# A change to a kernel

A Trainium2 kernel in Tile. Each change is traced through the code before it is run; then its result is given, and at the end why.

## The inputs

From the reference program:

~~~python
kernel_name = 'mk_conv_seq_d2_conv_nhwc256_1bb9ec'
~~~

The reference program's inputs, by name, type and shape:

~~~text
x: float32 [4, 64, 64, 256]
L0_conv_Wq: float32 [256, 32]
L0_conv_bq: float32 [32]
L0_conv_Wk: float32 [256, 32]
L0_conv_bk: float32 [32]
L0_conv_Wv: float32 [256, 256]
L0_conv_bv: float32 [256]
L0_conv_gamma: float32 []
L1_conv_w_perc: float32 [768, 1, 3, 3]
L1_conv_b_perc: float32 [768]
L1_conv_w_up1: float32 [512, 768, 1, 1]
L1_conv_b_up1: float32 [512]
L1_conv_w_up2: float32 [256, 512, 1, 1]
L1_conv_b_up2: float32 [256]
L1_conv_w_qkv: float32 [768, 256]
L1_conv_b_qkv: float32 [768]
~~~

## The kernel

This version passes the check below. Parts that the changes do not touch are left out, as marked.

~~~python
from contextlib import ExitStack
from itertools import chain
import concourse.bass as bass
import concourse.tile as tile
from concourse import mybir
from concourse.masks import make_identity
from concourse._compat import with_exitstack
F32 = mybir.dt.float32
AF = mybir.ActivationFunctionType
ALU = mybir.AluOpType
AX = mybir.AxisListType
PSUM = bass.MemoryType.PSUM
P = 128
B, H, W, C = 4, 64, 64, 256
N = H * W
CQK = C // 8
CH = C // P
HP, WP = H + 2, W + 2
NB = 512
RB = NB // W
NBLK = N // NB
NT = N // P
TPB = NB // P
TAPS = 9
KR, KW = 4, W // 2
HALO = KR // 2
QR, QW = KR + 2, KW + 1
UP = KR // 2 + 1
MULT = 3
NPC = MULT * CH
HID = 2 * C
NHC = HID // P
NEG = -1.0e30
GRP = P // CQK
NG = NT // GRP
NSLOT = B * NBLK
WATCH_MAX = 1.0e22
LAG_PERC, LAG_HID, LAG_ATT = 2, 3, 5
# ... lines 39 to 58 left out
):
    nc = tc.nc
    const = ctx.enter_context(tc.tile_pool(name="const", bufs=1))
    def loaded(src, name, shape=None, queue=None):
        t = const.tile(list(shape or src.shape), F32, tag=name, name=name)
        (queue or nc.sync).dma_start(out=t, in_=src)
        return t
    ones = const.tile([P, P], F32, tag="ones", name="ones")
    watched = const.tile([P, NB], F32, tag="watched", name="watched")
    bad = const.tile([P, 1], mybir.dt.int32, tag="bad", name="bad")
    def unshifted():
        fctx = ExitStack()
        pool = fctx.enter_context(tc.tile_pool(name="fast", bufs=1))
        psum = fctx.enter_context(tc.tile_pool(name="fastp", bufs=1, space=PSUM))
        def tile_of(shape, tag, name, bufs=1):
            return pool.tile(shape, F32, tag=tag, name=name, bufs=bufs)
        def bank(tag, name):
            return psum.tile([P, NB], F32, tag=tag, name=name, bufs=2)
        turns = ["m"]
        def job_bank(name):
            turns.append(turns.pop(0))
            return bank("m", name) if turns[-1] == "m" else turns[-1]
        xp = pool.tile([P, CH, HP * WP], F32, tag="xp", name="xp")
        xv = xp.rearrange("p c (h w) -> p c h w", w=WP)
        def renew(slot, cs=slice(0, CH)):
            b, g = divmod(slot, NBLK)
            at = slice((1 + g * RB) * WP, (1 + (g + 1) * RB) * WP)
            nc.sync.dma_start(out=xp[:, cs, at], in_=x[b, :, cs, at])
        wqk = pool.tile([P, CH, 2, CQK], F32, tag="wqk", name="wqk")
        nc.scalar.dma_start(out=wqk, in_=w_qk)
# ... lines 89 to 94 left out
        bqk2 = pool.tile([P, 1], F32, tag="bqk2", name="bqk2")
# ... lines 96 to 100 left out
        renew(3)
        nc.gpsimd.memset(ones, 1.0)
        nc.gpsimd.memset(watched, 0.0)
        for c in range(CH):
            nc.gpsimd.memset(xp[:, c, 0:WP], 0.0)
            nc.gpsimd.memset(xp[:, c, (HP - 1) * WP :], 0.0)
        near = pool.tile([P, 2, QR, QW], F32, tag="near", name="near")
# ... lines 108 to 120 left out
        ident = pool.tile([P, P], F32, tag="ident", name="ident")
        make_identity(nc, ident)
        def watch(values):
            nc.gpsimd.tensor_tensor(watched, watched, values, ALU.add)
        queries, keys, values, staged = {}, {}, {}, {}
# ... lines 126 to 152 left out
        def project_qk(s):
# ... lines 154 to 161 left out
            st = tile_of([P, NB], "st", f"st_{s}")
# ... lines 163 to 169 left out
            for r in range(2):
# ... lines 171 to 178 left out
                if s + r:
                    nc.sync.dma_start(
                        out=packed[:, bass.ts(s + r, NB)], in_=st[at : at + CQK, :]
                    )
        def project_v(s, pair, tag="m"):
            xc = staged[s]
            if pair == 0:
                values[s] = tile_of([P, TPB, C], "v", f"v_{s}", NBLK + 1)
            ps = bank(tag, f"v_{s}_{pair}")
            for i in range(2):
                for kin in range(CH):
                    nc.tensor.matmul(
                        ps[:, i * C : (i + 1) * C],
                        lhsT=xc[:, kin, bass.ts(2 * pair + i, P)], rhs=wv[:, kin, :],
                        start=(kin == 0), stop=(kin == CH - 1),
                    )
            nc.vector.tensor_tensor(
                values[s][:, 2 * pair : 2 * pair + 2, :],
                ps.rearrange("p (t c) -> p t c", c=C),
                bv.unsqueeze(1).to_broadcast([P, 2, C]),
                ALU.add,
            )
        def projections(s):
            pair = [lambda: project_qk(s)] if s % 2 == 0 else []
            return pair + [lambda: project_v(s, 0), lambda: project_v(s, 1)]
        def spread_queries(s):
            queries[s] = tile_of([P, NB], "qa", f"qa_{s}", 2)
            for j in range(GRP):
                nc.sync.dma_start(
                    out=queries[s][j * CQK : (j + 1) * CQK, :],
                    in_=packed[:, bass.ts(s, NB)],
                )
        energies, weights, sums, accs = {}, {}, {}, {}
        def energy(s, G):
            e = psum.tile([P, GRP, NB], F32, tag="e", name=f"e_{s}_{G}", bufs=1)
            key = keys[s - s % NBLK + G]
            for j in range(GRP):
                rows = slice(j * CQK, (j + 1) * CQK)
                nc.tensor.matmul(
                    e[:, j, :], lhsT=key[rows, :], rhs=queries[s][rows, :],
                    start=True, stop=True,
                )
            energies[s, G] = e
        def weight(s, G, half):
            p = tile_of([P, 2, NB], "p", f"p_{s}_{G}_{half}", 3)
            nc.scalar.activation(p, energies[s, G][:, 2 * half : 2 * half + 2, :], AF.Exp)
            weights[s, G, half] = p
        def product(s, G, half):
            p = weights[s, G, half]
            first = G == 0 and half == 0
            if first:
                accs[s] = [bank("acc", f"acc_{s}_{c}") for c in range(CH)]
            v = values[s - s % NBLK + G]
            for i in range(2):
# ... lines 233 to 238 left out
        def add_up(s, G, half):
            p = weights[s, G, half]
            if G == 0 and half == 0:
                sums[s] = tile_of([P, 2, NB], "den", f"den_{s}")
                nc.vector.tensor_copy(sums[s], p)
                return
            den = sums[s]
            nc.vector.tensor_tensor(den, den, p, ALU.add)
            if G == NG - 1 and half == 1:
                nc.vector.tensor_tensor(den[:, 0, :], den[:, 0, :], den[:, 1, :], ALU.add)
        def finish(s, parts=((0, RB),)):
            g = s % NBLK
            den, acc = sums.pop(s), accs.pop(s)
            dps = bank("m", f"dps_{s}")
            nc.tensor.matmul(dps, lhsT=ones, rhs=den[:, 0, :], start=True, stop=True)
            rden = tile_of([P, NB], "rden", f"rden_{s}", 2)
            os = [tile_of([P, NB], "o", f"o_{s}_{c}", 3) for c in range(CH)]
            for r0, r1 in parts:
                n = slice(r0 * W, r1 * W)
                nc.vector.reciprocal(rden[:, n], dps[:, n])
                for c, o in enumerate(os):
                    nc.vector.scalar_tensor_tensor(
                        o[:, n], acc[c][:, n], gam[:, 0:1], rden[:, n], ALU.mult, ALU.mult
                    )
                for c, o in enumerate(os):
                    dst = xv[:, c, 1 + g * RB + r0 : 1 + g * RB + r1, 1 : 1 + W]
                    nc.vector.tensor_tensor(
                        dst, o[:, n].rearrange("p (h w) -> p h w", w=W), dst, ALU.add
                    )
                if r1 == RB:
                    watch(den[:, 0, :])
                    watch(rden)
                    for o in os:
                        watch(o)
                yield
        percs, hids, hs = {}, {}, {}
        NPERC = NPC + 3
        def spare(name):
            return tile_of([P, TPB, C], "v", name, NBLK + 1).rearrange(
                "p (a t) c -> p a (t c)", a=2
            )
        def perceive(s, parts):
            g = s % NBLK
            ahead = s >= NSLOT - LAG_PERC
            percs.setdefault(s, {})
            def begin(i):
                if not ahead:
                    perc = tile_of([P, NB], "perc", f"perc_{s}_{i}", NPERC)
                else:
                    if i % 2 == 0:
                        percs[s, i] = spare(f"perc_{s}_{i}")
                    perc = percs[s, i - i % 2][:, i % 2, :]
                percs[s][i] = perc
                tap_of(i, 0, 0, RB)
            def tap_of(i, tap, r0, r1):
                half, j = divmod(i, MULT)
                dy, dx = divmod(tap, 3)
                acc = percs[s][i].rearrange("p (h w) -> p h w", w=W)[:, r0:r1, :]
                win = xv[:, half, g * RB + dy + r0 : g * RB + dy + r1, dx : dx + W]
                wt = wperc[:, half, j, tap : tap + 1]
                if tap == 0:
                    nc.scalar.activation(
                        acc, win, AF.Identity, bias=bperc[:, half, j : j + 1], scale=wt
                    )
                else:
                    nc.vector.scalar_tensor_tensor(acc, win, wt, acc, ALU.mult, ALU.add)
            for i, taps, r0, r1 in parts:
                if taps[0] == 0:
                    if i not in percs[s]:
                        begin(i)
                    if ahead and i + 1 < NPC:
                        begin(i + 1)
                for tap in taps:
                    if tap > 0:
                        tap_of(i, tap, r0, r1)
                        yield
        whole = [(i, range(TAPS), 0, RB) for i in range(NPC)]
        LOW = TAPS - 3
# ... lines 317 to 320 left out
        lower = [(i, range(LOW, TAPS), RB - 1, RB) for i in range(NPC)]
        def hidden(s, d):
            if d == 0:
                hids[s] = tile_of([P, NHC, NB], "hid", f"hid_{s}")
            ps = job_bank(f"hid_{s}_{d}")
            for i in range(NPC):
                nc.tensor.matmul(
                    ps, lhsT=wup1[:, i, bass.ts(d, P)], rhs=percs[s][i],
                    start=(i == 0), stop=(i == NPC - 1),
                )
            nc.scalar.activation(hids[s][:, d, :], ps, AF.Gelu, bias=bup1[:, d : d + 1])
        def below(s):
            hs[s] = tile_of([P, CH, 2, HALO + RB, KW], "h", f"h_{s}", 3)
            if s == 0:
                nc.vector.memset(hs[s][:, :, :, :HALO, :], 0.0)
            else:
                nc.scalar.copy(hs[s][:, :, :, :HALO, :], hs[s - 1][:, :, :, RB:, :])
            if s == NSLOT:
                nc.vector.memset(hs[s][:, :, :, HALO : 2 * HALO, :], 0.0)
        def pixels(s, c):
            return hs[s][:, c, :, HALO:, :].rearrange("p a h w -> p h a w")
        def update(s, c):
            g = s % NBLK
            if c == 0:
                below(s)
            ps = job_bank(f"dx_{s}_{c}")
            for d in range(NHC):
                nc.tensor.matmul(
# ... lines 349 to 351 left out
            for half in range(2):
                cols = slice(half * KW, (half + 1) * KW)
                nc.vector.scalar_tensor_tensor(
# ... lines 355 to 357 left out
                    xv[:, c, 1 + g * RB : 1 + (g + 1) * RB, 1 + cols.start : 1 + cols.stop],
                    ALU.add, ALU.add,
                )
        guides, lvs, near_ws, lsums, lrdens, pads, spares, results = [], {}, {}, {}, {}, {}, {}, {}
        wg = pool.tile([P, CH, C], F32, tag="wg", name="wg")
        small = pool.tile([P, 2 * CH + 1], F32, tag="small", name="small")
        bg, wc, bc = small[:, :CH], small[:, CH : 2 * CH], small[0:1, 2 * CH :]
        def combine_steps():
            names, ws, turned = ("wq", "wk"), [], []
            for i, name in enumerate(names):
                w = tile_of([P, CH, C], "perc", f"{name}_in", NPERC)
                nc.sync.dma_start(out=w, in_=w_qkv[:, :, i * C : (i + 1) * C])
                ws.append(w)
            yield
            for name, w in zip(names, ws):
                t = tile_of([P, CH, C], "perc", f"{name}_turned", NPERC)
                ps = job_bank(f"{name}_turning")
                for d in range(CH):
                    for kin in range(CH):
# ... lines 377 to 380 left out
                nc.vector.tensor_copy(t, ps.rearrange("p (d c) -> p d c", c=C))
                turned.append(t)
                yield
            wq, wk = turned
            ps = job_bank("wg")
# ... lines 386 to 410 left out
            nc.vector.tensor_copy(small[:, : 2 * CH], ps[:, : 2 * CH])
            nc.vector.tensor_scalar(bc, ps[0:1, 4:5], -(C**-0.5), None, ALU.mult)
            yield
        def guide(s, i):
            if s == 0 and i == 0:
                guides.append(tile_of([P, CH, UP + RB, W], "lq", "lq"))
                nc.vector.memset(guides[0][:, :, :UP, :], 0.0)
            elif i == 0:
                nc.scalar.copy(guides[0][:, :, :UP, :], guides[0][:, :, RB:, :])
            ps = job_bank(f"g_{s}_{i}")
            for kin in range(CH):
                nc.tensor.matmul(
# ... lines 423 to 425 left out
            nc.scalar.activation(
                guides[0][:, i, UP:, :].rearrange("p h w -> p (h w)"), ps, AF.Identity,
                bias=bg[:, i : i + 1],
            )
        def border(s):
            g = s % NBLK
            ps = job_bank(f"c_{s}")
            row = {0: 0, NBLK - 1: RB - 1}.get(g)
            n_side = 2 * RB
            parts = [
                (slice(half * RB, (half + 1) * RB), lambda h, half=half: h[:, :, half, half * (KW - 1)])
                for half in range(2)
            ]
            if row is not None:
                parts.append((slice(n_side, n_side + W), lambda h: h[:, row]))
            for to, of in parts:
                for kin in range(CH):
                    nc.tensor.matmul(
                        ps[0:1, to], lhsT=wc[:, kin : kin + 1], rhs=of(pixels(s, kin)),
                        start=(kin == 0), stop=(kin == CH - 1),
                    )
            n = parts[-1][0].stop
            if s < NSLOT - 1:
                pad = tile_of([1, 2 * RB + W], "pad", f"pad_{s}")
            else:
                pads["last"] = tile_of([P, NB], "st", f"pad_{s}")
                nc.gpsimd.memset(pads["last"], 0.0)
                pad = pads["last"][0:1, : 2 * RB + W]
            nc.scalar.activation(pad[:, :n], ps[0:1, :n], AF.Exp, bias=bc, scale=-(C**-0.5))
            nc.gpsimd.tensor_scalar(pad[:, :n], pad[:, :n], 3.0, None, ALU.mult)
            pads[s] = pad
            if s == NSLOT - 1:
                ends = both(pad)[1][:, 0 : W : W - 1]
                nc.gpsimd.tensor_scalar(ends, ends, 2.0 / 3.0, None, ALU.mult)
        def keys_of(s, t, half, kin):
            return hs[s][:, kin, half, t * KR : (t + 1) * KR, :].rearrange("p h w -> p (h w)")
        def local_values(s, t):
            ps = job_bank(f"lv_{s}_{t}")
            for half in range(2):
                for kin in range(CH):
# ... lines 466 to 468 left out
                        start=(kin == 0), stop=(kin == CH - 1),
                    )
            for half in range(2):
                if s < NSLOT:
                    lvs[s, t, half] = tile_of([P, C], "lv", f"lv_{s}_{t}_{half}", 8)
                else:
                    if not half:
                        pair = spare(f"lv_{s}")
                    lvs[s, t, half] = pair[:, half, :C]
                lv = lvs[s, t, half]
                nc.vector.tensor_tensor(lv, ps[:, half * C : (half + 1) * C], blv, ALU.add)
                if s >= NSLOT - 1:
                    square = tile_of([P, 2, NB], "den", f"lv_{s}_{t}_{half}_2")[:, 0, :C]
                    nc.gpsimd.tensor_tensor(square, lv, lv, ALU.mult)
                    nc.gpsimd.tensor_tensor(watched[:, :C], watched[:, :C], square, ALU.add)
        def pieces(s):
            return (
                ((s, 0), slice(0, 3), slice(3, 6)),
                ((s, 1), slice(1, 7), slice(0, 6)),
                ((s + 1, 0), slice(5, 8), slice(0, 3)),
            )
        def columns(half):
            return slice(half * (KW - 1), half * (KW - 1) + QW)
        def scores(s, half):
            g = s % NBLK
            ps = job_bank(f"s_{s}_{half}")
            tiles, rows, top = (2, QR, 0) if s < NSLOT else (1, UP, RB)
            n = tiles * rows * QW
            for t in range(tiles):
                for kin in range(CH):
                    nc.tensor.matmul(
                        ps[:, t * QR * QW : t * QR * QW + rows * QW].rearrange(
                            "p (h w) -> p h w", w=QW
                        ),
                        lhsT=keys_of(s, t, half, kin),
                        rhs=guides[0][:, kin, top + t * KR : top + t * KR + rows, columns(half)],
                        start=(kin == 0), stop=(kin == CH - 1),
                    )
            if s < NSLOT - 1:
                p = tile_of([P, 2 * QR * QW], f"lp{half}", f"lp_{s}_{half}", 2)
            else:
                if not half:
                    spares[s] = spare(f"lp_{s}")
                p = spares[s][:, half, : 2 * QR * QW]
            near_ws[s, half] = p.rearrange("p (t h w) -> p t h w", t=2, w=QW)
            nc.scalar.activation(p[:, :n], ps[:, :n], AF.Exp, scale=C**-0.5)
            engine = nc.vector if s >= NSLOT - 2 else nc.gpsimd
            pv = p[:, :n].rearrange("p (t n) -> p t n", t=tiles)
            mask = near[:, half, :rows, :].rearrange("p h w -> p (h w)")
            engine.tensor_tensor(
                pv, pv, mask.unsqueeze(1).to_broadcast([P, tiles, rows * QW]), ALU.mult
            )
            if g == 0:
                nc.gpsimd.memset(p[P // 2 :, : UP * QW], 0.0)
                if s < NSLOT:
                    nc.gpsimd.memset(p[: P // 2, UP * QW : QR * QW], 0.0)
            if s >= NSLOT - 1:
                nc.gpsimd.tensor_tensor(watched[:, :n], watched[:, :n], p[:, :n], ALU.add)
        def both(pad):
            side, line = pad[:, : 2 * RB], pad[:, 2 * RB : 2 * RB + W]
            return side.rearrange("p (w h) -> p h w", w=2), line
        def local_sum(s):
            g = s % NBLK
            t = tile_of([P, NB], "lsum", f"lsum_{s}")
            tv = t.rearrange("p (h w) -> p h w", w=W)
            engine = nc.vector if s >= NSLOT - 2 else nc.gpsimd
            engine.memset(t, 0.0)
            for half in range(2):
                for (block, t_), rows, of in pieces(s):
                    to = tv[:, rows, columns(half)]
                    engine.tensor_tensor(to, to, near_ws[block, half][:, t_, of, :], ALU.add)
            one = t[0:1, :].rearrange("p (h w) -> p h w", w=W)
            side, line = both(pads.pop(s))
            edge = one[:, :, 0 : W : W - 1]
            nc.gpsimd.tensor_tensor(edge, edge, side, ALU.add)
            for at, row in ((0, 0), (NBLK - 1, RB - 1)):
                if g == at:
                    ends = line[:, 0 : W : W - 1]
                    nc.gpsimd.tensor_scalar(ends, ends, 2.0 / 3.0, None, ALU.mult)
                    nc.gpsimd.tensor_tensor(one[:, row, :], one[:, row, :], line, ALU.add)
            watch(t)
            lsums[s] = t
        def local_denominator(s):
            ps = job_bank(f"ld_{s}")
            if s < NSLOT - 1:
                nc.tensor.matmul(ps, lhsT=ones, rhs=lsums.pop(s), start=True, stop=True)
            else:
                pv = ps.rearrange("p (h w) -> p h w", w=W)
                side, line = both(pads["last"])
                todo = [
                    (pv[:, rows, columns(half)], near_ws[block, half][:, t, of, :])
                    for half in range(2) for (block, t), rows, of in pieces(s)
                ]
                todo += [(pv[:, :, 0 : W : W - 1], side), (pv[:, RB - 1, :], line)]
                for i, (to, p) in enumerate(todo):
                    nc.tensor.matmul(
                        to, lhsT=ones, rhs=p, start=(i == 0), stop=(i == len(todo) - 1),
                        skip_group_check=True,
                    )
            lrdens[s] = tile_of([P, NB], "rden", f"lrden_{s}", 2)
            nc.vector.reciprocal(lrdens[s], ps)
            watch(lrdens[s])
        def local_product(s, c):
            b, g = divmod(s, NBLK)
            ps = job_bank(f"lo_{s}_{c}")
            pv = ps.rearrange("p (h w) -> p h w", w=W)
            todo = [(half, *piece) for half in range(2) for piece in pieces(s)]
            for i, (half, (block, t), rows, of) in enumerate(todo):
                nc.tensor.matmul(
                    pv[:, rows, columns(half)],
                    lhsT=lvs[block, t, half][:, bass.ts(c, P)],
                    rhs=near_ws[block, half][:, t, of, :],
                    start=(i == 0), stop=(i == len(todo) - 1), skip_group_check=True,
                )
            o = tile_of([P, NB], "o", f"lo_{s}_{c}", 3)
            nc.vector.tensor_tensor(o, ps, lrdens[s], ALU.mult)
            if s < NSLOT - 1:
                watch(o)
            engine, res = nc.gpsimd, o
            if s >= NSLOT - 2:
                if c == 0:
                    results[s] = tile_of([P, CH, NB], "xc", f"res_{s}", 2)
                engine, res = nc.vector, results[s][:, c, :]
            ov, rv = (t.rearrange("p (h a w) -> p h a w", a=2, w=KW) for t in (o, res))
            engine.tensor_tensor(rv, ov, pixels(s, c), ALU.add)
            nc.sync.dma_start(out=out[b, :, c, bass.ts(g, NB)], in_=res)
        def job(f, s, *args, n=NSLOT):
            return [lambda: f(s, *args)] if 0 <= s < n else []
        fetch(0)
        fetch(1)
        project_v(0, 0, "acc")
        project_qk(0)
        project_v(0, 1, "acc")
        for i in range(4, NBLK):
            renew(i)
# ... lines 604 to 614 left out
        wlv = pool.tile([P, CH, C], F32, tag="wlv", name="wlv")
        combine = combine_steps()
        def early(s):
            fetch(s)
            fetch(s + 1)
            project_qk(s)
# ... lines 621 to 623 left out
        for slot in range(NSLOT):
# ... lines 625 to 664 left out
            for point in range(points):
# ... lines 666 to 684 left out
                while stepped < min(n_steps, -(-(point + 1) * n_steps // (points - 2))):
                    next(conv, None)
                    stepped += 1
                if slot == 0 and point == NG:
                    next(combine)
                    blqk = loaded(b_lqk, "blqk")
                    wperc = loaded(w_perc, "wperc")
# ... lines 692 to 703 left out
            for _ in conv:
                pass
            if slot < NSLOT - 1:
                next(finish(slot))
        spread = psum.tile([P, GRP, NB], F32, tag="e", name="spread", bufs=1)
        turns[:] = [spread[:, 0], spread[:, 1], "m", spread[:, 2], spread[:, 3], "m"]
        last = NSLOT - 1
        conv = perceive(last, whole)
        def run(*jobs):
            for f, s, *args, steps in jobs:
                f(s, *args)
                for _ in range(steps):
                    next(conv, None)
        finishing = finish(last, ((0, 1), (1, RB)))
        next(finishing)
        run((guide, last - 2, 0, 0), (guide, last - 2, 1, 0))
        for _ in perceive(last - 1, lower):
            pass
        next(finishing)
        run(
            (scores, last - 2, 0, 1), (scores, last - 2, 1, 1), (local_sum, last - 3, 0),
            (hidden, last - 1, 0, 6), (hidden, last - 1, 1, 6), (local_denominator, last - 3, 0),
            (hidden, last - 1, 2, 6), (local_product, last - 3, 0, 1), (hidden, last - 1, 3, 6),
            (local_product, last - 3, 1, 1), (border, last - 2, 0), (update, last - 1, 0, 4),
            (update, last - 1, 1, 4), (local_values, last - 1, 0, 2), (guide, last - 1, 0, 2),
            (local_values, last - 1, 1, 2), (guide, last - 1, 1, 2), (scores, last - 1, 0, 2),
            (scores, last - 1, 1, 2), (local_sum, last - 2, 0),
        )
        for _ in conv:
            pass
        run(
            (hidden, last, 0, 0), (hidden, last, 1, 0), (local_denominator, last - 2, 0),
            (hidden, last, 2, 0), (local_product, last - 2, 0, 0), (hidden, last, 3, 0),
            (local_product, last - 2, 1, 0), (border, last - 1, 0), (update, last, 0, 0),
            (update, last, 1, 0), (below, NSLOT, 0), (local_values, last, 0, 0),
            (guide, last, 0, 0), (local_values, last, 1, 0), (guide, last, 1, 0),
            (local_values, NSLOT, 0, 0), (border, last, 0),
            (scores, last, 0, 0), (scores, last, 1, 0), (local_sum, last - 1, 0),
            (scores, NSLOT, 0, 0), (scores, NSLOT, 1, 0), (local_denominator, last - 1, 0),
            (local_product, last - 1, 0, 0), (local_product, last - 1, 1, 0),
            (local_denominator, last, 0), (local_product, last, 0, 0), (local_product, last, 1, 0),
        )
        good = tile_of([P, 3], "good", "good")
        nc.vector.tensor_reduce(good[:, 0:1], watched, axis=AX.X, op=ALU.add)
        nc.vector.tensor_scalar(good[:, 1:2], good[:, 0:1], -WATCH_MAX, None, ALU.is_ge)
        nc.vector.scalar_tensor_tensor(
            good[:, 2:3], good[:, 0:1], WATCH_MAX, good[:, 1:2], ALU.is_le, ALU.mult
        )
        ps = bank("m", "good_sum")
        nc.tensor.matmul(ps[:, :1], lhsT=ones, rhs=good[:, 2:3], start=True, stop=True)
        nc.vector.tensor_scalar(bad, ps[:, :1], P - 0.5, None, ALU.is_lt)
        fctx.close()
        return wv, bv, gam, wperc, bperc, wup1, bup1, wup2, bup2, blqk, blv
    def shifted():
        sctx = ExitStack()
        own = sctx.enter_context(tc.tile_pool(name="own", bufs=1))
        xpool = sctx.enter_context(tc.tile_pool(name="x", bufs=2))
        ps_acc = sctx.enter_context(tc.tile_pool(name="ps_acc", bufs=4, space=PSUM))
        ps_e = sctx.enter_context(tc.tile_pool(name="ps_e", bufs=2, space=PSUM))
        ps_m = sctx.enter_context(tc.tile_pool(name="ps_m", bufs=2, space=PSUM))
        def bank(pool, tag, name):
            return pool.tile([P, NB], F32, tag=tag, name=name)
        def load_x(b):
            t = xpool.tile([P, CH, HP * WP], F32, tag="xp", name=f"xps_{b}")
            nc.sync.dma_start(out=t, in_=x[b])
            return t
        wqk = own.tile([P, CH, 2, CQK], F32, tag="wqk", name="wqk")
        nc.scalar.dma_start(out=wqk, in_=w_qk)
        wqkv = own.tile([P, CH, 3 * C], F32, tag="wqkv", name="wqkv")
        nc.scalar.dma_start(out=wqkv, in_=w_qkv)
        bqk = own.tile([CQK, 2], F32, tag="bqk", name="bqk")
        nc.scalar.dma_start(out=bqk, in_=b_qk)
        ident = own.tile([P, P], F32, tag="ident", name="ident")
        make_identity(nc, ident)
        zrow = own.tile([P, WP], F32, tag="zrow", name="zrow")
        nc.gpsimd.memset(zrow, 0.0)
        mask = own.tile([P, 4, WP], F32, tag="mask", name="mask")
        nc.gpsimd.memset(mask, 0.0)
        for half in range(2):
# ... lines 783 to 792 left out
        def layer0_shifted(b, xp, pool, ppool):
            xv = xp.rearrange("p c (h w) -> p c h w", w=WP)
            def tokens(kin, row, rows):
                return xv[:, kin, 1 + row : 1 + row + rows, 1 : 1 + W]
            qa = pool.tile([CQK + 1, N], F32, tag="qa", name=f"qas_{b}")
            ka = pool.tile([CQK + 1, N], F32, tag="ka", name=f"kas_{b}")
            v = pool.tile([P, NT, C], F32, tag="v", name=f"vs_{b}")
            nc.gpsimd.memset(ka[CQK : CQK + 1, :], 1.0)
            for g in range(NBLK):
                cols = bass.ts(g, NB)
                xc = ppool.tile([P, CH, NB], F32, tag="xc", name=f"xcs_{b}_{g}", bufs=2)
# ... lines 804 to 834 left out
            def max_step(g, step):
                i, chunk = divmod(step, NBLK)
                if step == 0:
                    maxes[g] = ppool.tile(
# ... lines 839 to 848 left out
            def max_end(g):
                nmx = ppool.tile([P, TPB], F32, tag="nmx", name=f"nmxs_{b}_{g}", bufs=2)
                nc.vector.reduce_max(nmx, maxes.pop(g), axis=AX.X, negate=True)
                ps = bank(ps_m, "m", f"mrows_{b}_{g}")
                for i in range(TPB):
                    nc.tensor.transpose(ps[:1, bass.ts(i, P)], nmx[:, i : i + 1], ident)
                nc.scalar.copy(qa[CQK : CQK + 1, bass.ts(g, NB)], ps[:1, :])
# ... lines 856 to 858 left out
            for g in range(NBLK):
                acc = [bank(ps_acc, "acc", f"accs_{b}_{g}_{c}") for c in range(CH)]
                den = ppool.tile([P, NB], F32, tag="den", name=f"dens_{b}_{g}", bufs=2)
                for m in range(NT):
# ... lines 863 to 867 left out
                    p = ppool.tile([P, NB], F32, tag="p", name=f"ps_{b}_{g}_{m}", bufs=4)
# ... lines 869 to 884 left out
                rden = ppool.tile([P, NB], F32, tag="rden", name=f"rdens_{b}_{g}", bufs=1)
                nc.vector.reciprocal(rden, dps)
                for c in range(CH):
                    o = ppool.tile([P, NB], F32, tag="o", name=f"os_{b}_{g}_{c}", bufs=2)
# ... lines 889 to 895 left out
        def layer1_shifted(b, xp, pool):
            xv = xp.rearrange("p c (h w) -> p c h w", w=WP)
            hs, qs, ks, vbs, vas = {}, {}, {}, {}, {}
            def pointwise(k):
                perc = pool.tile([P, NPC, NB], F32, tag="perc", name=f"percs_{b}_{k}", bufs=2)
# ... lines 901 to 915 left out
                hid = pool.tile([P, NHC, NB], F32, tag="hid", name=f"hids_{b}_{k}", bufs=2)
# ... lines 917 to 924 left out
                h = pool.tile([P, CH, NB], F32, tag="h", name=f"hs_{b}_{k}", bufs=3)
# ... lines 926 to 940 left out
            def project(k):
                h = hs[k]
                q = pool.tile([P, CH, NB], F32, tag="q", name=f"qs_{b}_{k}", bufs=2)
                kk = pool.tile([P, CH, RB, WP], F32, tag="k", name=f"ks_{b}_{k}", bufs=3)
# ... lines 945 to 959 left out
                vb = pool.tile([P, TPB, C], F32, tag="vb", name=f"vbs_{b}_{k}", bufs=3)
# ... lines 961 to 977 left out
            def outer_values(k):
                va = pool.tile([P, TPB, C], F32, tag="va", name=f"vas_{b}_{k}", bufs=1)
# ... lines 980 to 991 left out
            def local_attention(k):
                va, vb, q = outer_values(k), vbs[k], qs[k]
                oT = [bank(ps_acc, "acc", f"oTs_{b}_{k}_{c}") for c in range(CH)]
                for t in range(TPB):
# ... lines 996 to 1012 left out
                    sm = pool.tile([P, 4 * WP], F32, tag="sm", name=f"sms_{b}_{k}_{t}", bufs=2)
# ... lines 1014 to 1017 left out
                    nmx = pool.tile([P, 1], F32, tag="nm1", name=f"nm1s_{b}_{k}_{t}", bufs=2)
                    nc.vector.reduce_max(nmx, sm, axis=AX.X, negate=True)
                    pe = pool.tile([P, 4, WP], F32, tag="pe", name=f"pes_{b}_{k}_{t}", bufs=2)
                    den = pool.tile([P, 1], F32, tag="den1", name=f"den1s_{b}_{k}_{t}", bufs=2)
# ... lines 1022 to 1024 left out
                    rden = pool.tile([P, 1], F32, tag="rd1", name=f"rd1s_{b}_{k}_{t}", bufs=2)
                    nc.vector.reciprocal(rden, den)
                    pn = pool.tile([P, 4, W], F32, tag="pn", name=f"pns_{b}_{k}_{t}", bufs=2)
# ... lines 1028 to 1035 left out
                    pTs = pool.tile([P, 2, P], F32, tag="pTs", name=f"pTss_{b}_{k}_{t}", bufs=2)
# ... lines 1037 to 1044 left out
                o = pool.tile([P, CH, NB], F32, tag="o1", name=f"o1s_{b}_{k}", bufs=2)
# ... lines 1046 to 1055 left out
        for b in range(B):
# ... lines 1057 to 1059 left out
            with tc.tile_pool(name=f"l0_{b}", bufs=1) as pool, tc.tile_pool(
# ... lines 1061 to 1063 left out
            with tc.tile_pool(name=f"l1_{b}", bufs=2) as pool:
# ... lines 1065 to 1070 left out
def kernel(**inputs):
# ... lines 1072 to 1075 left out
    def on_partitions(w):
        return w.reshape(-1, P, *w.shape[1:]).swapaxes(0, 1)
# ... lines 1078 to 1099 left out
    for name, v in laid.items():
        v = np.ascontiguousarray(v)
        arrays[f"in_{name}"] = v
        args.append(
            nc.dram_tensor(f"in_{name}", v.shape, mybir.dt.from_np(v.dtype), kind="ExternalInput").ap()
        )
    args.append(nc.dram_tensor("out_0", (B, P, CH, N), F32, kind="ExternalOutput").ap())
# ... lines 1107 to 1112 left out
~~~

## The check

Each version is built for the chip and then run in the instruction-level simulator with its race detector on. The run must end, and the outputs must be finite and agree with the reference within bounds. A version can fail by a data race, a semaphore race, a deadlock, NaN or inf, wrong values, a read of memory that it has not written, or a refusal by the build. The simulator fills memory that was never written with NaN and refuses most reads of bytes that still belong to an earlier tile. Tile gives a tile its slot at its first write; tiles of one tag take their slots in the order in which the code first writes them, while other ready work may be reordered; a deadlock over slots is found when the kernel is built.

## Change 1, to the kernel above

~~~diff
--- before.py
+++ after.py
@@ -70,6 +70,8 @@
         fctx = ExitStack()
         pool = fctx.enter_context(tc.tile_pool(name="fast", bufs=1))
         psum = fctx.enter_context(tc.tile_pool(name="fastp", bufs=1, space=PSUM))
+        ectx = ExitStack()
+        epsum = ectx.enter_context(tc.tile_pool(name="faste", bufs=1, space=PSUM))
         def tile_of(shape, tag, name, bufs=1):
             return pool.tile(shape, F32, tag=tag, name=name, bufs=bufs)
         def bank(tag, name):
@@ -77,7 +79,7 @@
         turns = ["m"]
         def job_bank(name):
             turns.append(turns.pop(0))
-            return bank("m", name) if turns[-1] == "m" else turns[-1]
+            return bank("m", name) if turns[-1] == "m" else turns[-1](name)
         xp = pool.tile([P, CH, HP * WP], F32, tag="xp", name="xp")
         xv = xp.rearrange("p c (h w) -> p c h w", w=WP)
         def renew(slot, cs=slice(0, CH)):
@@ -210,7 +212,7 @@
                 )
         energies, weights, sums, accs = {}, {}, {}, {}
         def energy(s, G):
-            e = psum.tile([P, GRP, NB], F32, tag="e", name=f"e_{s}_{G}", bufs=1)
+            e = epsum.tile([P, GRP, NB], F32, tag="e", name=f"e_{s}_{G}", bufs=1)
             key = keys[s - s % NBLK + G]
             for j in range(GRP):
                 rows = slice(j * CQK, (j + 1) * CQK)
@@ -265,12 +267,15 @@
                     nc.vector.tensor_tensor(
                         dst, o[:, n].rearrange("p (h w) -> p h w", w=W), dst, ALU.add
                     )
-                if r1 == RB:
-                    watch(den[:, 0, :])
-                    watch(rden)
-                    for o in os:
-                        watch(o)
+                if r1 < RB:
+                    yield
+            watch(den[:, 0, :])
+            if len(parts) > 1:
                 yield
+            watch(rden)
+            for o in os:
+                watch(o)
+            yield
         percs, hids, hs = {}, {}, {}
         NPERC = NPC + 3
         def spare(name):
@@ -358,7 +363,7 @@
                     xv[:, c, 1 + g * RB : 1 + (g + 1) * RB, 1 + cols.start : 1 + cols.stop],
                     ALU.add, ALU.add,
                 )
-        guides, lvs, near_ws, lsums, lrdens, pads, spares, results = [], {}, {}, {}, {}, {}, {}, {}
+        guides, lvs, near_ws, lsums, lrdens, late, results, totals = [], {}, {}, {}, {}, {}, {}, {}
         wg = pool.tile([P, CH, C], F32, tag="wg", name="wg")
         small = pool.tile([P, 2 * CH + 1], F32, tag="small", name="small")
         bg, wc, bc = small[:, :CH], small[:, CH : 2 * CH], small[0:1, 2 * CH :]
@@ -427,10 +432,16 @@
                 guides[0][:, i, UP:, :].rearrange("p h w -> p (h w)"), ps, AF.Identity,
                 bias=bg[:, i : i + 1],
             )
+        pad = pool.tile([P, 2 * RB + W], F32, tag="pad", name="pad")
+        nc.vector.memset(pad, 0.0)
+        pad_side = pad[:, : 2 * RB].rearrange("p (w h) -> p h w", w=2)
+        pad_line = pad[:, 2 * RB :]
+        DIRECT = NSLOT - LAG_HID - 1
+        def edge_row(s):
+            return {0: 0, NBLK - 1: RB - 1}.get(s % NBLK)
         def border(s):
-            g = s % NBLK
             ps = job_bank(f"c_{s}")
-            row = {0: 0, NBLK - 1: RB - 1}.get(g)
+            row = edge_row(s)
             n_side = 2 * RB
             parts = [
                 (slice(half * RB, (half + 1) * RB), lambda h, half=half: h[:, :, half, half * (KW - 1)])
@@ -445,17 +456,11 @@
                         start=(kin == 0), stop=(kin == CH - 1),
                     )
             n = parts[-1][0].stop
-            if s < NSLOT - 1:
-                pad = tile_of([1, 2 * RB + W], "pad", f"pad_{s}")
-            else:
-                pads["last"] = tile_of([P, NB], "st", f"pad_{s}")
-                nc.gpsimd.memset(pads["last"], 0.0)
-                pad = pads["last"][0:1, : 2 * RB + W]
-            nc.scalar.activation(pad[:, :n], ps[0:1, :n], AF.Exp, bias=bc, scale=-(C**-0.5))
-            nc.gpsimd.tensor_scalar(pad[:, :n], pad[:, :n], 3.0, None, ALU.mult)
-            pads[s] = pad
-            if s == NSLOT - 1:
-                ends = both(pad)[1][:, 0 : W : W - 1]
+            one = pad[0:1, :]
+            nc.scalar.activation(one[:, :n], ps[0:1, :n], AF.Exp, bias=bc, scale=-(C**-0.5))
+            nc.gpsimd.tensor_scalar(one[:, :n], one[:, :n], 3.0, None, ALU.mult)
+            if row is not None:
+                ends = one[:, n_side : n : W - 1]
                 nc.gpsimd.tensor_scalar(ends, ends, 2.0 / 3.0, None, ALU.mult)
         def keys_of(s, t, half, kin):
             return hs[s][:, kin, half, t * KR : (t + 1) * KR, :].rearrange("p h w -> p (h w)")
@@ -469,12 +474,12 @@
                         start=(kin == 0), stop=(kin == CH - 1),
                     )
             for half in range(2):
-                if s < NSLOT:
+                if s < NSLOT - 2:
                     lvs[s, t, half] = tile_of([P, C], "lv", f"lv_{s}_{t}_{half}", 8)
                 else:
                     if not half:
-                        pair = spare(f"lv_{s}")
-                    lvs[s, t, half] = pair[:, half, :C]
+                        late[s, t] = tile_of([P, NB], "perc", f"lv_{s}_{t}", NPERC)
+                    lvs[s, t, half] = late[s, t][:, half * C : (half + 1) * C]
                 lv = lvs[s, t, half]
                 nc.vector.tensor_tensor(lv, ps[:, half * C : (half + 1) * C], blv, ALU.add)
                 if s >= NSLOT - 1:
@@ -504,13 +509,17 @@
                         rhs=guides[0][:, kin, top + t * KR : top + t * KR + rows, columns(half)],
                         start=(kin == 0), stop=(kin == CH - 1),
                     )
-            if s < NSLOT - 1:
+            if s < NSLOT - 2:
                 p = tile_of([P, 2 * QR * QW], f"lp{half}", f"lp_{s}_{half}", 2)
             else:
-                if not half:
-                    spares[s] = spare(f"lp_{s}")
-                p = spares[s][:, half, : 2 * QR * QW]
-            near_ws[s, half] = p.rearrange("p (t h w) -> p t h w", t=2, w=QW)
+                if s < NSLOT:
+                    late[s] = tile_of([P, NB], "perc", f"lp_{s}_{half}", NPERC)
+                elif not half:
+                    late[s] = tile_of([P, NB], "lsum", f"lp_{s}")
+                p = late[s][:, : 2 * QR * QW]
+                if s == NSLOT:
+                    p = late[s][:, half * C : half * C + QR * QW]
+            near_ws[s, half] = p.rearrange("p (t h w) -> p t h w", h=QR, w=QW)
             nc.scalar.activation(p[:, :n], ps[:, :n], AF.Exp, scale=C**-0.5)
             engine = nc.vector if s >= NSLOT - 2 else nc.gpsimd
             pv = p[:, :n].rearrange("p (t n) -> p t n", t=tiles)
@@ -522,52 +531,50 @@
                 nc.gpsimd.memset(p[P // 2 :, : UP * QW], 0.0)
                 if s < NSLOT:
                     nc.gpsimd.memset(p[: P // 2, UP * QW : QR * QW], 0.0)
-            if s >= NSLOT - 1:
+            if s >= DIRECT:
                 nc.gpsimd.tensor_tensor(watched[:, :n], watched[:, :n], p[:, :n], ALU.add)
-        def both(pad):
-            side, line = pad[:, : 2 * RB], pad[:, 2 * RB : 2 * RB + W]
-            return side.rearrange("p (w h) -> p h w", w=2), line
         def local_sum(s):
-            g = s % NBLK
             t = tile_of([P, NB], "lsum", f"lsum_{s}")
             tv = t.rearrange("p (h w) -> p h w", w=W)
-            engine = nc.vector if s >= NSLOT - 2 else nc.gpsimd
-            engine.memset(t, 0.0)
+            nc.gpsimd.memset(t, 0.0)
             for half in range(2):
                 for (block, t_), rows, of in pieces(s):
                     to = tv[:, rows, columns(half)]
-                    engine.tensor_tensor(to, to, near_ws[block, half][:, t_, of, :], ALU.add)
+                    nc.gpsimd.tensor_tensor(to, to, near_ws[block, half][:, t_, of, :], ALU.add)
             one = t[0:1, :].rearrange("p (h w) -> p h w", w=W)
-            side, line = both(pads.pop(s))
             edge = one[:, :, 0 : W : W - 1]
-            nc.gpsimd.tensor_tensor(edge, edge, side, ALU.add)
-            for at, row in ((0, 0), (NBLK - 1, RB - 1)):
-                if g == at:
-                    ends = line[:, 0 : W : W - 1]
-                    nc.gpsimd.tensor_scalar(ends, ends, 2.0 / 3.0, None, ALU.mult)
-                    nc.gpsimd.tensor_tensor(one[:, row, :], one[:, row, :], line, ALU.add)
+            nc.gpsimd.tensor_tensor(edge, edge, pad_side[0:1], ALU.add)
+            row = edge_row(s)
+            if row is not None:
+                nc.gpsimd.tensor_tensor(one[:, row, :], one[:, row, :], pad_line[0:1], ALU.add)
             watch(t)
             lsums[s] = t
+        def local_total(s):
+            ps = bank("acc", f"ld_{s}") if s >= DIRECT else job_bank(f"ld_{s}")
+            totals[s] = ps
+            if s < DIRECT:
+                nc.tensor.matmul(ps, lhsT=ones, rhs=lsums.pop(s), start=True, stop=True)
+                return
+            pv = ps.rearrange("p (h w) -> p h w", w=W)
+            todo = [
+                (pv[:, rows, columns(half)], near_ws[block, half][:, t, of, :])
+                for half in range(2) for (block, t), rows, of in pieces(s)
+            ]
+            todo.append((pv[:, :, 0 : W : W - 1], pad_side))
+            if edge_row(s) is not None:
+                todo.append((pv[:, edge_row(s), :], pad_line))
+            for i, (to, p) in enumerate(todo):
+                nc.tensor.matmul(
+                    to, lhsT=ones, rhs=p, start=(i == 0), stop=(i == len(todo) - 1),
+                    skip_group_check=True,
+                )
+        def local_reciprocal(s):
+            lrdens[s] = tile_of([P, NB], "rden", f"lrden_{s}", 2)
+            nc.vector.reciprocal(lrdens[s], totals.pop(s))
+            watch(lrdens[s])
         def local_denominator(s):
-            ps = job_bank(f"ld_{s}")
-            if s < NSLOT - 1:
-                nc.tensor.matmul(ps, lhsT=ones, rhs=lsums.pop(s), start=True, stop=True)
-            else:
-                pv = ps.rearrange("p (h w) -> p h w", w=W)
-                side, line = both(pads["last"])
-                todo = [
-                    (pv[:, rows, columns(half)], near_ws[block, half][:, t, of, :])
-                    for half in range(2) for (block, t), rows, of in pieces(s)
-                ]
-                todo += [(pv[:, :, 0 : W : W - 1], side), (pv[:, RB - 1, :], line)]
-                for i, (to, p) in enumerate(todo):
-                    nc.tensor.matmul(
-                        to, lhsT=ones, rhs=p, start=(i == 0), stop=(i == len(todo) - 1),
-                        skip_group_check=True,
-                    )
-            lrdens[s] = tile_of([P, NB], "rden", f"lrden_{s}", 2)
-            nc.vector.reciprocal(lrdens[s], ps)
-            watch(lrdens[s])
+            local_total(s)
+            local_reciprocal(s)
         def local_product(s, c):
             b, g = divmod(s, NBLK)
             ps = job_bank(f"lo_{s}_{c}")
@@ -585,7 +592,7 @@
             if s < NSLOT - 1:
                 watch(o)
             engine, res = nc.gpsimd, o
-            if s >= NSLOT - 2:
+            if s >= DIRECT:
                 if c == 0:
                     results[s] = tile_of([P, CH, NB], "xc", f"res_{s}", 2)
                 engine, res = nc.vector, results[s][:, c, :]
@@ -705,8 +712,11 @@
                 pass
             if slot < NSLOT - 1:
                 next(finish(slot))
-        spread = psum.tile([P, GRP, NB], F32, tag="e", name="spread", bufs=1)
-        turns[:] = [spread[:, 0], spread[:, 1], "m", spread[:, 2], spread[:, 3], "m"]
+        ectx.close()
+        spread = fctx.enter_context(tc.tile_pool(name="fasts", bufs=1, space=PSUM))
+        def spread_bank(name):
+            return spread.tile([P, NB], F32, tag="s", name=name, bufs=GRP)
+        turns[:] = [spread_bank, spread_bank, "m"]
         last = NSLOT - 1
         conv = perceive(last, whole)
         def run(*jobs):
@@ -721,27 +731,30 @@
             pass
         next(finishing)
         run(
-            (scores, last - 2, 0, 1), (scores, last - 2, 1, 1), (local_sum, last - 3, 0),
-            (hidden, last - 1, 0, 6), (hidden, last - 1, 1, 6), (local_denominator, last - 3, 0),
-            (hidden, last - 1, 2, 6), (local_product, last - 3, 0, 1), (hidden, last - 1, 3, 6),
-            (local_product, last - 3, 1, 1), (border, last - 2, 0), (update, last - 1, 0, 4),
-            (update, last - 1, 1, 4), (local_values, last - 1, 0, 2), (guide, last - 1, 0, 2),
-            (local_values, last - 1, 1, 2), (guide, last - 1, 1, 2), (scores, last - 1, 0, 2),
-            (scores, last - 1, 1, 2), (local_sum, last - 2, 0),
+            (scores, last - 2, 0, 0), (scores, last - 2, 1, 0),
+            (hidden, last - 1, 0, 6), (hidden, last - 1, 1, 6), (hidden, last - 1, 2, 6),
+            (local_total, last - 3, 0), (border, last - 2, 0), (hidden, last - 1, 3, 6),
+            (update, last - 1, 0, 4), (update, last - 1, 1, 4), (local_values, last - 1, 0, 2),
+            (guide, last - 1, 0, 2), (local_values, last - 1, 1, 2), (guide, last - 1, 1, 2),
+            (scores, last - 1, 0, 2), (scores, last - 1, 1, 2), (local_total, last - 2, 0),
+            (border, last - 1, 0),
         )
         for _ in conv:
             pass
+        next(finishing)
         run(
-            (hidden, last, 0, 0), (hidden, last, 1, 0), (local_denominator, last - 2, 0),
-            (hidden, last, 2, 0), (local_product, last - 2, 0, 0), (hidden, last, 3, 0),
-            (local_product, last - 2, 1, 0), (border, last - 1, 0), (update, last, 0, 0),
-            (update, last, 1, 0), (below, NSLOT, 0), (local_values, last, 0, 0),
-            (guide, last, 0, 0), (local_values, last, 1, 0), (guide, last, 1, 0),
-            (local_values, NSLOT, 0, 0), (border, last, 0),
-            (scores, last, 0, 0), (scores, last, 1, 0), (local_sum, last - 1, 0),
-            (scores, NSLOT, 0, 0), (scores, NSLOT, 1, 0), (local_denominator, last - 1, 0),
-            (local_product, last - 1, 0, 0), (local_product, last - 1, 1, 0),
-            (local_denominator, last, 0), (local_product, last, 0, 0), (local_product, last, 1, 0),
+            (hidden, last, 0, 0), (local_reciprocal, last - 3, 0), (hidden, last, 1, 0),
+            (local_product, last - 3, 0, 0), (local_product, last - 3, 1, 0),
+            (local_reciprocal, last - 2, 0), (hidden, last, 2, 0),
+            (local_product, last - 2, 0, 0), (hidden, last, 3, 0), (local_product, last - 2, 1, 0),
+            (update, last, 0, 0), (update, last, 1, 0), (below, NSLOT, 0),
+            (local_values, last, 0, 0), (guide, last, 0, 0), (local_values, last, 1, 0),
+            (guide, last, 1, 0), (local_values, NSLOT, 0, 0),
+            (scores, last, 0, 0), (scores, last, 1, 0), (local_total, last - 1, 0),
+            (border, last, 0), (scores, NSLOT, 0, 0), (scores, NSLOT, 1, 0),
+            (local_reciprocal, last - 1, 0), (local_product, last - 1, 0, 0),
+            (local_total, last, 0), (local_reciprocal, last, 0), (local_product, last - 1, 1, 0),
+            (local_product, last, 0, 0), (local_product, last, 1, 0),
         )
         good = tile_of([P, 3], "good", "good")
         nc.vector.tensor_reduce(good[:, 0:1], watched, axis=AX.X, op=ALU.add)
~~~

### Trace

1. The hunks in diff order.
 - Pools: a new PSUM pool `faste` on `ectx`. `energy` takes tag "e" (4 banks) from it.
 - `job_bank`: a non-"m" turn is now called with the name.
 - `finish`: the watches move after the loop, with an extra yield when there are two parts.
 - Dictionaries: `pads` and `spares` go; `late` and `totals` come.
 - `pad`: one permanent `[P, 80]` tile zeroed by VectorE, with views `pad_side` and `pad_line`. `border` writes its row 0 and scales the corner entries itself.
 - `local_values`: s >= 30 uses tag "perc".
 - `scores`: s = 30, 31 use "perc" and s = 32 uses "lsum".
 - `local_sum` runs only on gpsimd. `local_denominator` is split into `local_total` and `local_reciprocal`; s >= 28 uses direct matmuls into an "acc" bank.
 - `local_product`: s >= 28 writes to "xc" tiles.
 - Tail: `ectx.close()`, pool `fasts` with tag "s" in 4 slots, new turns, new job lists.

2. PSUM count. `fastp` shows "m" x 2 and "acc" x 2, so 4 banks. "e" is `[P, 4, 512]` F32, 8192 bytes per partition, 4 banks. The total is 8, the limit the Trainium skill gives. `ectx.close()` precedes the opening of `fasts`, whose 4 tiles of 2048 bytes fill the same 4 banks. `faste` was the last pool opened on PSUM and is closed first, so the stack order holds, and `fctx.close()` later closes `fasts` before `fastp`. All `energy` and `weight` calls of slot 31 have been issued by then, since `finish(last)` needs their products. Closed.

3. The turns. The list is `[spread_bank, spread_bank, "m"]`. Call 1 (`guide 29,0`) takes an "s" tile, call 2 (`guide 29,1`) an "s" tile, call 3 (`scores 29,0`) an "m" tile. `dps_31` holds one "m" slot until the reciprocal of the second part, issued at the second `next(finishing)`, before call 3. Every job tile is read within its own job. Closed.

4. `finish`. With the default single part, r1 = RB gives no yield in the loop; den, rden and both o are watched, and then it yields, so `next(finish(slot))` does everything as before. With `((0, 1), (1, RB))`, next 1 stops after row 0, next 2 does rows 1 to 7 and watches den, next 3 watches rden and o. The tail calls next three times, the third after `conv`. Nothing is lost.

5. Could the "acc" tag deadlock? `acc_31_0` and `acc_31_1` have their last read in next 2, before run 1. `local_total(28)` and `local_total(29)` then take both banks. Run 2 issues `local_reciprocal(28)` and `local_reciprocal(29)` before `local_total(30)`; `local_reciprocal(30)` comes before `local_total(31)`. No third tile is requested while two await later readers in code order. Closed by the order of the run lists.

6. "rden" has two slots. `rden_31` is last read in next 3, ahead of `local_reciprocal(28)`. `lrden_29` comes after product 28. `lrden_30` needs `lrden_28`, already done. `lrden_31` is written before `(local_product, last - 1, 1, 0)`, which still reads `lrden_30`, but `lrden_29` ended with product 29. The three "o" slots: `o_31_0` and `o_31_1` end in next 3, and no `lo` tile is written between next 2 and next 3. Closed.

7. "perc" has NPERC = 6 + 3 = 9 slots. Tail first writes: `lv_30_0`, `lv_30_1`, `lp_30_0`, `lp_30_1`, `lv_31_0`, `lv_31_1`, `lv_32_0`, `lp_31_0`, `lp_31_1`. That is exactly 9. Percs of slots 30 and 31 come from tag "v" because `ahead` is s >= 30; percs of 29 were consumed by `hidden(29)`, which the printed tail does not issue, so it belongs to the loop. None of the nine needs another's slot.

8. "lv" and "lp". `lp_29` needs the slots of `lp_27`, whose last reader is `local_product(27)`, before the tail since the tail starts with 28. `lp_30` no longer uses that tag, so delaying product 28 into run 2 blocks nothing. "lv" has 8 slots for four tiles each of 28 and 29 at most; `lv_30` went to "perc". Closed.

9. "h" has three slots, and product 28 is now late. `below(30)` in `update(30, 0)` needs `hs_27`, read by product 27 in the loop. `below(31)` needs `hs_28`: `pixels(28)` is read in both products of 28, ahead of `(update, last, 0, 0)`. `below(32)` needs `hs_29`: both products of 29 come before it. Closed.

10. "lsum" has one slot: `lp_32` takes it. `local_sum` is not called from 28 on, and `lsum_27` is popped by its `local_denominator` in the loop. The s = 32 slices are `0:198` and `256:454`, inside 512. n = 1 * 3 * 33 = 99; the view with h = 6 gives t = 1, and the reader uses rows `0:3`, exactly the 99 written columns. No unwritten byte is read.

11. The shared `pad`. Does any border overwrite values still needed? Tail order: `local_total(28)`, `border(29)`, `local_total(29)`, `border(30)`, `local_total(30)`, `border(31)`, `local_total(31)`. Each border is followed by its own reader before the next border. In the slot loop the corresponding job lines are left out; the printed old tail put `local_sum(28)` ahead of `border(29)`, and the old tag had one slot. The loop order itself cannot be confirmed.

12. Pad contents. `nc.vector.memset(pad, 0.0)` covers 128 x 80, and later writes touch only row 0, so `lhsT=ones` over 128 partitions adds row 0 alone. For an edge slot n = 80 and `one[:, 16:80:63]` gives columns 16 and 79, the line's two ends, scaled by 2/3 once. `local_sum` no longer scales, so there is no double factor. Slots 28, 29 and 30 have no edge row, and slot 31 has row 7. Stale line data is read only if `edge_row` is set. Correct.

13. Direct totals. Rows `0:3`, `1:7`, `5:8` and columns `0:33`, `31:64` cover the 8 x 64 bank. Start is set only at i = 0. The Trainium skill says `first_mm` clears the bits of the bank in the written quadrants, and later matmuls overwrite where a bit is clear and add where it is set. All 128 output partitions are written, so overlaps add and fresh columns overwrite. Pad side `[P, 8, 2]` matches `pv[:, :, 0:64:63]`.

14. Data availability. Total 28 needs scores 29, total 29 scores 30, total 30 scores 31, total 31 scores 32: each is earlier. Products need lvs of s + 1, t = 0: 29 from the loop, 30 in run 1, 31 and 32 before their products. `guides[0]` is overwritten by guide 30 after scores 29 and by guide 31 after scores 30. Closed.

15. Engine legality. gpsimd touches only SBUF (`pad`, `p`, `watched`, `t`); VectorE reads PSUM in `reciprocal` and in the product with one PSUM input. "xc" results for 28 to 31 share two slots; `res_30` waits for the stores of `res_28`, and those are issued earlier. The adds to `watched` use n up to 396, within 512, of values written just before.

16. Weighing. No certain fault was found. The riskiest new access is the single `pad`, overwritten by each border; in the tail it is closed by the alternation in step 11, and only the unprinted loop order leaves a doubt, which would show as wrong values. The forecast is a pass.

Verdict before the run: it passes the check (chance of passing: 82 in 100).

### Result

The version passed the check. It also gave the right result on a Trainium2 chip.

## Why change 1 passed

A near version deadlocked:

~~~text
DeadlockException: Deadlock detected!
Tile lp_32_0_13003 (needed by I-13004, InstActivation from kernel.py::521) is waiting for a slot of tag 'perc' of pool 'fast' (bufs=9); all of that tag's slots are held by lp_30_0_12766, lp_30_1_12777, lp_31_0_12969, lp_31_1_12978, lv_30_0_12732, lv_30_1_12750, lv_31_0_12918, lv_31_1_12937, lv_32_0_12955.
If the tiles on a line above must be live at the same time, raise bufs= for their tag or give some of them another tag.
  line 1118, in kernel: with tile.TileContext(nc) as tc:
~~~

From that version to this one:

~~~diff
--- before.py
+++ after.py
@@ -513,6 +513,8 @@
                 p = tile_of([P, 2 * QR * QW], f"lp{half}", f"lp_{s}_{half}", 2)
             else:
-                if s < NSLOT or not half:
+                if s < NSLOT:
                     late[s] = tile_of([P, NB], "perc", f"lp_{s}_{half}", NPERC)
+                elif not half:
+                    late[s] = tile_of([P, NB], "lsum", f"lp_{s}")
                 p = late[s][:, : 2 * QR * QW]
                 if s == NSLOT:
~~~

The tightest place is tag "perc": `NPERC = NPC + 3`, with NPC = 6, gives nine slots. The tail first writes `lv_30_0`, `lv_30_1`, `lp_30_0`, `lp_30_1`, `lv_31_0`, `lv_31_1`, `lv_32_0`, `lp_31_0` and `lp_31_1` there: nine tiles. None is free when `scores(NSLOT, ...)` comes. The products of slots 30 and 31, in code after it, still read all nine.

The near version's `if s < NSLOT or not half:` made `lp_32_0` a tenth tile of that tag. The message names exactly the nine as holders and `lp_32_0` as the waiter. The build found this deadlock, so that version gave no program.

This version writes `elif not half:` and `late[s] = tile_of([P, NB], "lsum", f"lp_{s}")`. The one-slot tag "lsum" has no other tile in the tail, which never calls `local_sum`; `lsums` is popped only for s < `DIRECT` = 28. That `lsum_27` is finished in the slot loop rests on left-out lines, and the pass bears it out.

The deciding rule, that a tile waits while all slots of its tag are held, and deadlocks if the holders' remaining readers cannot run before it, comes from the message and the check's statement on slots; the count comes from the code. The passing version ran correctly in the simulator and gave the right result on the chip.

The trace in hindsight. Steps 7 and 10 decided it: the count of nine tiles for nine "perc" slots, and `lp_32` placed in the idle "lsum" slot. Recounted: `DIRECT` is 28; the slices are 0:198 and 256:454 with 99 columns written in each; the corner columns of `pad` are 16 and 79.

Step 16 ranked the shared `pad` as the riskiest access, whereas the near version broke on the slot count that step 7 had closed with no slot to spare. Steps 2, 8, 10 and 11, and parts of 7, 9 and 14, lean on the left-out slot loop; step 11 said so. The pass shows no fault there in the simulated run, including the order of `border` against the reader of `pad`.

To carry over. When late tiles are moved into a tag with a fixed slot count, list every tile of that tag whose readers come after the new tile's first write; if they already fill the slots and those readers cannot run before it, raise `bufs=` for the tag or check that the extra tile goes to a tag with a free slot.
